# Filler matmuls on the tensor engine in the prologue and the main iteration

A Trainium2 kernel in raw Bass, reviewed for correctness before it was run.

## The reference

~~~python
import numpy as np
import jax
import jax.numpy as jnp
def _softmax(x, axis=-1):
    return jax.nn.softmax(x, axis=axis)
def _gelu(x):
    return jax.nn.gelu(x, approximate=True)
def _silu(x):
    return jax.nn.silu(x)
def _sigmoid(x):
    return jax.nn.sigmoid(x)
def _layernorm(x, axis=-1, eps=1e-05):
    m = jnp.mean(x, axis=axis, keepdims=True)
    v = jnp.var(x, axis=axis, keepdims=True)
    return (x - m) / jnp.sqrt(v + eps)
def _scatter_add(tgt, idx, src, axis=0):
    return tgt.at[idx].add(src)
def _segment_sum(src, seg, n):
    return jax.ops.segment_sum(src, seg, n)
kernel_name = 'mk_seq_preln_d1_jaxref_r8_f4f777'
def setup_inputs(seed: int=0):
    np.random.seed(seed)
    _w = jnp.asarray
    def _L0_attn_setup():
        import jax, jax.numpy as jnp
        import numpy as np
        import math
        D = 128
        H = 16
        HEAD_D = D // H
        T = 256
        B = 4
        key = jax.random.key(seed)
        k1, k2, k3 = jax.random.split(key, 3)
        x = jax.random.normal(k1, (B, T, D), dtype=jnp.float32)
        w_attn = jax.random.normal(k2, (D, D + 2 * HEAD_D), dtype=jnp.float32) * (1.0 / math.sqrt(D))
        w_proj = jax.random.normal(k3, (D, D), dtype=jnp.float32) * (1.0 / math.sqrt(D))
        return {'x': x, 'w_attn': w_attn, 'w_proj': w_proj}
    _L0_attn_in = _L0_attn_setup()
    def _L0_ffn_setup():
        import jax, jax.numpy as jnp
        import numpy as np
        DIM = 128
        HEADS = 8
        NUM_EXPERTS = 8192
        NUM_KEYS = 32
        DIM_KEY = 64
        TOPK = 16
        def _rmsnorm(v, g):
            scale = jnp.sqrt(jnp.asarray(v.shape[-1], v.dtype))
            n = jnp.maximum(jnp.linalg.norm(v, axis=-1, keepdims=True), 1e-12)
            return v / n * g * scale
        key = jax.random.key(seed)
        ks = jax.random.split(key, 6)
        B, N = (2, 64)
        x = jax.random.normal(ks[0], (B, N, DIM), dtype=jnp.float32)
        gamma = jnp.ones((DIM,), dtype=jnp.float32)
        wq = jax.random.normal(ks[1], (2 * HEADS * DIM_KEY, DIM), dtype=jnp.float32) * 0.02
        keys = jax.random.normal(ks[2], (HEADS, NUM_KEYS, 2, DIM_KEY), dtype=jnp.float32) * 0.02
        table_down = jax.random.normal(ks[3], (NUM_EXPERTS, DIM), dtype=jnp.float32) * 0.02
        table_up = jax.random.normal(ks[4], (NUM_EXPERTS, DIM), dtype=jnp.float32) * 0.02
        return {'x': x, 'gamma': gamma, 'wq': wq, 'keys': keys, 'table_down': table_down, 'table_up': table_up}
    _L0_ffn_in = _L0_ffn_setup()
    _d = {'L0_attn_x': _L0_attn_in['x'], 'L0_attn_w_attn': _L0_attn_in['w_attn'], 'L0_attn_w_proj': _L0_attn_in['w_proj'], 'L0_ffn_gamma': _L0_ffn_in['gamma'], 'L0_ffn_wq': _L0_ffn_in['wq'], 'L0_ffn_keys': _L0_ffn_in['keys'], 'L0_ffn_table_down': _L0_ffn_in['table_down'], 'L0_ffn_table_up': _L0_ffn_in['table_up']}
    _x0 = _d['L0_attn_x']
    _d['L0_attn_x'] = jax.random.normal(jax.random.fold_in(jax.random.key(seed), 1), (16, 256, 128), dtype=_x0.dtype)
    del _x0
    return _d
def reference(L0_attn_x, L0_attn_w_attn, L0_attn_w_proj, L0_ffn_gamma, L0_ffn_wq, L0_ffn_keys, L0_ffn_table_down, L0_ffn_table_up):
    def _L0_attn_ref(x, w_attn, w_proj):
        import jax, jax.numpy as jnp
        import numpy as np
        import math
        D = 128
        H = 16
        HEAD_D = D // H
        T = 256
        B = 4
        Bv, Tv, _ = x.shape
        qkv = x @ w_attn
        q = qkv[..., :D].reshape(Bv, Tv, H, HEAD_D).transpose(0, 2, 1, 3)
        k = qkv[..., D:D + HEAD_D]
        v = qkv[..., D + HEAD_D:]
        scale = 1.0 / math.sqrt(HEAD_D)
        att = jnp.einsum('bhqd,bkd->bhqk', q, k) * scale
        causal = jnp.tril(jnp.ones((Tv, Tv), dtype=bool))
        att = jnp.where(causal[None, None, :, :], att, -jnp.inf)
        att = jax.nn.softmax(att, axis=-1)
        y = jnp.einsum('bhqk,bkd->bhqd', att, v)
        y = y.transpose(0, 2, 1, 3).reshape(Bv, Tv, D)
        return y @ w_proj
    def _L0_ffn_ref(x, gamma, wq, keys, table_down, table_up):
        import jax, jax.numpy as jnp
        import numpy as np
        DIM = 128
        HEADS = 8
        NUM_EXPERTS = 8192
        NUM_KEYS = 32
        DIM_KEY = 64
        TOPK = 16
        def _rmsnorm(v, g):
            scale = jnp.sqrt(jnp.asarray(v.shape[-1], v.dtype))
            n = jnp.maximum(jnp.linalg.norm(v, axis=-1, keepdims=True), 1e-12)
            return v / n * g * scale
        B, N, D = x.shape
        xn = _rmsnorm(x, gamma)
        gate = xn
        q = gate @ wq.T
        q = q.reshape(B, N, 2, HEADS, DIM_KEY).transpose(2, 0, 1, 3, 4)
        sim = jnp.einsum('pbnhd,hkpd->pbnhk', q, keys)
        sx, ix = jax.lax.top_k(sim[0], TOPK)
        sy, iy = jax.lax.top_k(sim[1], TOPK)
        all_scores = (sx[..., :, None] + sy[..., None, :]).reshape(B, N, HEADS, TOPK * TOPK)
        all_indices = (ix[..., :, None] * NUM_KEYS + iy[..., None, :]).reshape(B, N, HEADS, TOPK * TOPK)
        scores, pk = jax.lax.top_k(all_scores, TOPK)
        indices = jnp.take_along_axis(all_indices, pk, axis=-1)
        wd = table_down[indices]
        wu = table_up[indices]
        h = jnp.einsum('bnd,bnhkd->bnhk', xn, wd)
        h = jax.nn.gelu(h, approximate=False) * jax.nn.softmax(scores, axis=-1)
        out = jnp.einsum('bnhk,bnhkd->bnd', h, wu)
        return out
    x = L0_attn_x
    x = x + _L0_attn_ref(_layernorm(x, axis=-1), L0_attn_w_attn, L0_attn_w_proj)
    x = x + _L0_ffn_ref(_layernorm(x, axis=-1), L0_ffn_gamma, L0_ffn_wq, L0_ffn_keys, L0_ffn_table_down, L0_ffn_table_up)
    return x
_drawn_inputs = setup_inputs
def setup_inputs(seed=0):
    import zlib
    import numpy as np
    out = dict(_drawn_inputs(seed))
    spreads = {'L0_ffn_gamma': (1.0, 0.6)}
    factors = {'L0_ffn_wq': 8.0, 'L0_ffn_keys': 8.0, 'L0_ffn_table_down': 8.0, 'L0_ffn_table_up': 8.0}
    for name, (base, spread) in spreads.items():
        noise = np.random.default_rng([zlib.crc32(name.encode()), seed]).standard_normal(out[name].shape)
        drawn = base * np.exp(spread * noise) if base else spread * noise
        out[name] = jnp.asarray(drawn.astype(out[name].dtype))
    for name, factor in factors.items():
        out[name] = (out[name] * factor).astype(out[name].dtype)
    return out
~~~

## The kernel before

This version passed the check below.

Parts that the change does not touch are left out, as marked.

~~~python
import concourse.bass as bass
from concourse import mybir
from contextlib import ExitStack
FP32 = mybir.dt.float32
BF16 = mybir.dt.bfloat16
FP16 = mybir.dt.float16
ALU = mybir.AluOpType
ACT = mybir.ActivationFunctionType
AX = mybir.AxisListType
P = 128
BATCHES, T, D = 16, 256, 128
TILES = T // P
H, HD = 16, 8
FH, KEYS, DK = 8, 32, 64
EXPERTS = KEYS * KEYS
CH = EXPERTS // P
TOPK = 16
LISTS = 2 * FH
LN_EPS = 1e-5
MASKED = -float(2 ** 100)
LOWEST = -3.0e38
SIM_PEAK = float(2 ** 15)
Q_PIECE = (0, 0, 0, 1, 1, 2)
K_PIECE = (0, 1, 2, 0, 1, 0)
STACK = len(Q_PIECE) * HD
PAIR_BLOCKS = ((0, 1, 16), (1, 1, 8), (2, 2, 5), (4, 4, 3), (8, 8, 1))
PAIRS = sum(na * nb for _, na, nb in PAIR_BLOCKS)
BANK = 512
MAX_STEPS = 12
BUFS = 3
# ... lines 31 to 34 left out
def build(nc, x, w_attn, w_proj, gamma, wq, keys, down, up, consts, out):
    ctx = ExitStack()
    with ctx:
        def sb(name, shape, dt=FP32):
            return ctx.enter_context(nc.sbuf_tensor(name, shape, dt))
        raised = {}
        def signal(name, per_batch=1):
            sem = ctx.enter_context(nc.semaphore(name))
# ... lines 43 to 48 left out
        q_scratch = nc.dram_tensor("q_scratch", (P, 3, T), BF16, kind="Internal").ap()
        SEL = P + 2 * BANK + T
# ... lines 51 to 55 left out
        ones_row = cb[0:1, P + 2 * BANK:SEL]
        ident_h = sb("ident_h", [P, P], FP16)
        sel = sb("sel", [P, EXPERTS], FP16)
        wa = sb("wa", [P, D + 2 * HD])
        wp = sb("wp", [P, D])
# ... lines 61 to 129 left out
        score = [ctx.enter_context(nc.psum_tensor(f"score{n}", [P, EXPERTS], FP32)) for n in range(BUFS)]
        att = [score[2][:, n * BANK:(n + 1) * BANK] for n in range(2)]
        misc = [ctx.enter_context(nc.psum_tensor(f"misc{n}", [P, BANK], FP32)) for n in range(2)]
# ... lines 133 to 189 left out
        KEY_STEPS = 3 * LISTS
        PAIR_STEPS = len(PAIR_BLOCKS) + 1 + 3 * FH + 1
# ... lines 192 to 211 left out
        def schedule(eng, prologue, iteration):
            prologue()
            iteration(0, d=False, f=True, a=True, m=True, p=True)
            with eng.Fori(1, BATCHES - 3) as i:
                iteration(i, d=True, f=True, a=True, m=True, p=True)
            iteration(BATCHES - 3, d=True, f=True, a=True, m=True, p=False)
            iteration(BATCHES - 2, d=True, f=True, a=True, m=False, p=False)
            iteration(BATCHES - 1, d=True, f=True, a=False, m=False, p=False)
            iteration(BATCHES, d=True, f=False, a=False, m=False, p=False)
        @block.sync
        def _(eng):
# ... lines 223 to 416 left out
        def _(eng):
            def xhat_back(b):
                eng.wait_ge(xhat_tp, every(xhat_tp, b))
                if later(b):
                    eng.wait_ge(v_made, at(v_made, b, 0))
                eng.activation(xhat_t[:, :], misc[0][:, 0:T], ACT.Copy).then_inc(xhat_t_made, 1)
            def qk_high_piece(b):
                eng.wait_ge(qk_made, every(qk_made, b))
                if later(b):
                    eng.wait_ge(stack_in, at(stack_in, b, 0))
                    eng.wait_ge(ahead_in, at(ahead_in, b, 0))
                    eng.wait_ge(scratch_in, at(scratch_in, b, 0))
                eng.activation(qk_piece[:, 0, :], misc[1][:, :], ACT.Copy).then_inc(qk_high, 1)
            def qk_middle_piece(b):
                eng.wait_ge(qk_rest_made, every(qk_rest_made, b))
                eng.activation(qk_piece[:, 1, :], qk_rest[:, :], ACT.Copy).then_inc(qk_middle, 1)
            def v_back(b):
                eng.wait_ge(v_made, every(v_made, b))
                if later(b):
                    eng.wait_ge(v_copied, at(v_copied, b, 0))
                eng.activation(v_next[:, :, :], misc[0][:, 0:TILES * HD].rearrange("p (j e) -> p j e", e=HD),
                               ACT.Copy).then_inc(v_next_made, 1)
            def copy_v(b):
# ... lines 440 to 458 left out
            def max_back(b):
                eng.wait_ge(max_tp, every(max_tp, b))
                if later(b):
                    eng.wait_ge(max_row_in, at(max_row_in, b, 0))
                eng.activation(max_t[:, :], misc[0][0:H * TILES, 0:P], ACT.Copy).then_inc(max_t_made, 1)
            def att_exp(b, u):
                if u == 0 and later(b):
# ... lines 466 to 482 left out
            def xn_back(b):
                eng.wait_ge(xn_tp, every(xn_tp, b))
                if later(b):
                    eng.wait_ge(hidden, at(hidden, b, 0))
                    eng.wait_ge(sim_made, at(sim_made, b, 0))
                eng.activation(xn_t[:, :], misc[0][:, 0:T], ACT.Copy).then_inc(xn_t_made, 1)
            def sim_back(b, j):
                eng.wait_ge(sim_made, at(sim_made, b, j + 1))
                if later(b):
                    eng.wait_ge(key_step, at(key_step, b, 0))
                    eng.wait_ge(sim_low, at(sim_low, b, 0))
                eng.activation(sim[:, j, :], misc[1 - j][:, :], ACT.Copy).then_inc(sim_kept, 1)
            def sim_high_piece(b, j):
                eng.wait_ge(sim_kept, at(sim_kept, b, j + 1))
# ... lines 497 to 500 left out
            def pieces_back(b, j):
# ... lines 502 to 504 left out
                eng.activation(pieces_t[:, j, :, :].rearrange("p h t -> p (h t)"),
                               misc[j][:, :].bitcast(FP16), ACT.Copy).then_inc(piece_t_made, 1)
            def activate(b, j):
                if j == 0:
# ... lines 509 to 632 left out
        def _(eng):
# ... lines 634 to 647 left out
            def qk_remainder(b):
                eng.wait_ge(qk_high, every(qk_high, b))
                eng.wait_ge(qk_made, every(qk_made, b))
                if later(b):
                    eng.wait_ge(qk_low, at(qk_low, b, 0))
                eng.tensor_tensor(qk_rest[:, :], misc[1][:, :], qk_piece[:, 0, :],
                                  ALU.subtract).then_inc(qk_rest_made, 1)
            def fold_max(b, first, last):
# ... lines 656 to 670 left out
                eng.tensor_reduce(neg_max[:, :, :], halves[4][:, :, :, :], AX.X, ALU.max,
                                  negate=True).then_inc(max_step, 1)
            def make_y(b):
                if later(b):
                    eng.wait_ge(proj_made, at(proj_made, b, 0))
                eng.wait_ge(av_made, every(av_made, b))
                eng.reciprocal(y_t[:, :], misc[0][:, T:2 * T]).then_inc(y_inverse, 1)
                eng.wait_ge(y_inverse, every(y_inverse, b))
                eng.tensor_tensor(y_t[:, :], misc[0][:, 0:T], y_t[:, :], ALU.mult).then_inc(y_t_made, 1)
            def make_x2(b):
                eng.wait_ge(proj_made, every(proj_made, b))
# ... lines 682 to 686 left out
                eng.tensor_tensor(x2[:, :, :].rearrange("p j d -> p (j d)"),
                                  xres[:, :, :].rearrange("p j d -> p (j d)"),
                                  misc[1][:, 0:TILES * D], ALU.add).then_inc(x2_made, 1)
                eng.wait_ge(x2_made, every(x2_made, b))
                if later(b):
# ... lines 692 to 725 left out
            def select_pairs(b, j):
# ... lines 727 to 736 left out
                eng.tensor_reduce(size[:, j, :], ends, AX.XY, ALU.add,
                                  apply_absolute_value=True).then_inc(pair_step, 1)
                n += len(PAIR_BLOCKS)
                value = held(eng, at(pair_step, b, n))
# ... lines 741 to 799 left out
            def finish(b):
# ... lines 801 to 809 left out
                eng.tensor_tensor(fin[:, :, :].rearrange("p j d -> p (j d)"),
                                  residual[:, :, :].rearrange("p j d -> p (j d)"),
                                  misc[1][:, 0:TILES * D], ALU.add).then_inc(fin_made, 1)
            def prologue():
                ln1(0)
                eng.wait_ge(consts_in, 16)
                eng.tensor_copy(cb[:, :], consts_f[:, 0:SEL]).then_inc(setup_dve, 1)
                eng.tensor_copy(ident_h[:, :], consts_f[:, 0:P]).then_inc(setup_dve, 1)
                eng.tensor_copy(sel[:, :], consts_f[:, SEL:SEL + EXPERTS]).then_inc(setup_dve, 1)
                qk_remainder(0)
                ln1(1)
# ... lines 821 to 846 left out
                    select_keys(i, 0)
                if d:
                    gate(i - 1, 0)
                if f:
                    select_keys(i, 1)
                    select_pairs(i, 0)
                if a:
                    make_y(i + 1)
                if d:
                    gate(i - 1, 1)
                if a:
                    make_x2(i + 1)
                if f:
                    select_pairs(i, 1)
                    sum_best(i, 0)
                if p:
                    ln1(i + 3)
                if f:
                    log_sum_exp(i, 0)
                if m:
                    fold_max(i + 2, 0, 6)
                if f:
                    sum_best(i, 1)
                    for h in range(4):
                        mask(i, 0, h)
                    log_sum_exp(i, 1)
                    mask(i, 0, 4)
                    mask(i, 0, 5)
                if p:
                    qk_remainder(i + 3)
                if f:
                    mask(i, 0, 6)
                    mask(i, 0, 7)
                    mask(i, 1, 0)
                    if not a:
                        mask(i, 1, 1)
                        add_late_head(1)
                    for h in range(1 if a else 2, FH):
                        mask(i, 1, h)
                        if not a:
                            add_late_head(h)
                        if d and h == 4:
                            finish(i - 1)
                elif d:
                    finish(i - 1)
            schedule(eng, prologue, iteration)
        @block.tensor
        def _(eng):
            def fold_keys():
                eng.wait_ge(weights_in, 6 * 16)
                for l in range(LISTS):
                    ins = eng.matmul(score[0][:, BANK + l * KEYS:BANK + (l + 1) * KEYS], wqs[:, l * D:(l + 1) * D],
                                     keyt[:, l * KEYS:(l + 1) * KEYS], start=True, stop=True)
                ins.then_inc(wkey_made, 1)
            def two_transposes(bank, src, sig):
                for j in range(TILES):
                    ins = eng.transpose(bank[:, j * P:(j + 1) * P], src[:, j, :], ident[:, :])
                ins.then_inc(sig, 1)
            def xhat_transpose(b, reader, of_batch):
                eng.wait_ge(xhat_made, every(xhat_made, b))
                eng.wait_ge(reader, every(reader, of_batch))
                two_transposes(misc[0], xhat, xhat_tp)
            def project_qkv(b, reader, of_batch):
                eng.wait_ge(xhat_t_made, every(xhat_t_made, b))
                eng.wait_ge(reader, every(reader, of_batch))
                eng.matmul(misc[1][:, 0:T], wa[:, 0:D], xhat_t[:, :], start=True, stop=True)
                eng.matmul(misc[1][:, T:2 * T], wa[:, 2 * HD:D + 2 * HD], xhat_t[:, :],
                           start=True, stop=True).then_inc(qk_made, 1)
                for j in range(TILES):
                    ins = eng.matmul(misc[0][:, j * HD:(j + 1) * HD], xhat_t[:, j * P:(j + 1) * P],
                                     wa[:, D + HD:D + 2 * HD], start=True, stop=True)
                ins.then_inc(v_made, 1)
            def scores_for_max(b, u):
                if u == 0:
                    if later(b):
                        eng.wait_ge(att_probs, at(att_probs, b, 0))
                    eng.wait_ge(ahead_in, every(ahead_in, b))
                elif u > 1:
                    eng.wait_ge(max_kept, at(max_kept, b, u - 1))
                bank = att[u % 2]
                nh, nk, h0, j = (4, P, 4 * u, 0) if u < 4 else (2, T, 2 * (u - 4), 1)
                for n in range(nh):
                    eng.matmul(bank[:, n * nk:(n + 1) * nk], q_ahead[:, h0 + n, j * P:(j + 1) * P],
                               k_ahead[:, 0:nk], start=n == 0, stop=False)
                late = bank[:, :].rearrange("p (n k) -> p n k", k=nk)[:, :, nk - P:nk]
                ins = eng.matmul(late, ident_bf, mask_q[:, 0:nh, :], start=False, stop=True)
                ins.then_inc(max_scores, 1)
            def max_transpose(b, reader, of_batch):
                eng.wait_ge(max_step, every(max_step, b))
                eng.wait_ge(reader, every(reader, of_batch))
                eng.transpose(misc[0][0:H * TILES, 0:P], neg_max[:, :, :].rearrange("p h j -> p (h j)"),
                              ident[:, :]).then_inc(max_tp, 1)
            def scores_for_probs(b, u):
                if u == 0:
                    eng.wait_ge(stack_in, every(stack_in, b))
                    eng.wait_ge(max_row_in, every(max_row_in, b))
                    if not later(b):
                        eng.wait_ge(ones_in, 16)
                    if isinstance(b, int) and b < 2:
                        eng.wait_ge(max_kept, every(max_kept, b))
                    else:
                        eng.wait_ge(prob_masked, at(prob_masked, b - 2, TILES * FH - 1))
                elif u > 1:
                    eng.wait_ge(att_probs, at(att_probs, b, u - 1))
                bank = att[u % 2]
                if u < 8:
                    nq, k, q = T, k_stack[:, 0:P], q_stack[:, 2 * u:2 * u + 2, :]
                else:
                    nq, k, q = P, k_stack[:, P:T], q_stack[:, 4 * (u - 8):4 * (u - 7), P:T]
                eng.matmul(bank[:, :], k, q, start=True, stop=False)
                early = bank[:, :].rearrange("p (n t) -> p n t", t=nq)[:, :, 0:P]
                eng.matmul(early, ident_bf, mask_t[:, 0:BANK // nq, :], start=False, stop=True).then_inc(att_scores, 1)
            def weigh_values(b, j, reader, of_batch):
                if j == 0:
                    eng.wait_ge(v_copied, every(v_copied, b))
                    eng.wait_ge(reader, every(reader, of_batch))
                    eng.wait_ge(att_probs, at(att_probs, b, 8))
                else:
                    eng.wait_ge(att_probs, every(att_probs, b))
                for m in range(4):
                    for n in range(2):
                        for g in range(4):
                            block = (one_blocks[:, :] if n else v_blocks[:, j, :])[:, 32 * m:32 * m + 32]
                            rows = misc[0][32 * g:32 * g + 32, n * T:(n + 1) * T]
                            if j == 0:
                                eng.matmul(rows, block, probs0[:, 4 * g + m, :], start=m + n == 0, stop=False)
                            else:
                                ins = eng.matmul(rows[:, P:T], block, probs1[:, 4 * g + m, :], start=False,
                                                 stop=m + n == 4)
                if j == 1:
                    ins.then_inc(av_made, 1)
            def project_y(b, reader, of_batch):
                eng.wait_ge(y_t_made, every(y_t_made, b))
                eng.wait_ge(reader, every(reader, of_batch))
                for j in range(TILES):
                    ins = eng.matmul(misc[1][:, j * D:(j + 1) * D], y_t[:, j * P:(j + 1) * P], wp[:, :],
                                     start=True, stop=True)
                ins.then_inc(proj_made, 1)
            def xn_transpose(b, reader, of_batch):
                eng.wait_ge(xn_made, every(xn_made, b))
                eng.wait_ge(reader, every(reader, of_batch))
                two_transposes(misc[0], xn, xn_tp)
            def key_scores(b, j, reader, of_batch):
                eng.wait_ge(reader, every(reader, of_batch))
                eng.wait_ge(xn_t_made, every(xn_t_made, b))
                eng.matmul(misc[1 - j][:, :], xn_t[:, j * P:(j + 1) * P], wkey[:, :],
                           start=True, stop=True).then_inc(sim_made, 1)
            def hidden_units(b, j):
                if later(b):
                    eng.wait_ge(gated, at(gated, b - 1, j + 1))
                for c in range(CH):
                    ins = eng.matmul(score[j][:, c * P:(c + 1) * P], wdt[:, c * P:(c + 1) * P],
                                     xn_t[:, j * P:(j + 1) * P], start=True, stop=True)
                ins.then_inc(hidden, 1)
            def piece_transposes(b, j, reader, of_batch):
                eng.wait_ge(sim_kept, every(sim_kept, b))
                eng.wait_ge(reader, every(reader, of_batch))
                eng.wait_ge(sim_low, at(sim_low, b, j + 1))
                dst = misc[j][:, :].bitcast(FP16)
                for h in range(FH):
                    ins = eng.transpose(dst[:, h * P:(h + 1) * P],
                                        pieces[:, j, h, :, :].rearrange("p s k -> p (s k)"), ident_h[:, :])
                ins.then_inc(piece_tp, 1)
            def pair_scores(b, j, h, a, m):
                g = j * FH + h
                if h == 0:
                    eng.wait_ge(piece_t_made, at(piece_t_made, b, j + 1))
                if g < 2:
                    eng.wait_ge(act_made, at(act_made, b, g + 1))
                elif g == 2 and m:
                    eng.wait_ge(max_kept, every(max_kept, b + 2))
                elif g == 2 and a:
                    eng.wait_ge(att_probs, every(att_probs, b + 1))
                elif g == 2:
                    eng.wait_ge(prob_masked, at(prob_masked, b - 1, TILES * FH - 1))
                else:
                    eng.wait_ge(prob_masked, at(prob_masked, b, g - 2))
                for half in range(2):
                    cols = slice(half * BANK, (half + 1) * BANK)
                    ins = eng.matmul(score[g % BUFS][:, cols], pieces_t[:, j, h, :], sel[:, cols],
                                     start=True, stop=True)
                ins.then_inc(scores_made, 1)
            def acc_transposes(b, j):
                eng.wait_ge(prob_masked, every(prob_masked, b))
                if j == 1 and isinstance(b, int) and b == BATCHES - 1:
                    eng.wait_ge(late_added, FH - 1)
                else:
                    eng.wait_ge(acc_added, at(acc_added, b, (FH - 1) * (j + 1)))
                for c in range(CH):
                    ins = eng.transpose(score[j][:, c * P:(c + 1) * P], acc[:, j, c * P:(c + 1) * P], ident[:, :])
                ins.then_inc(acc_tp, 1)
            def expert_output(b, j, chunks, reader, of_batch):
                if j == 0 and chunks[0] == 0:
                    eng.wait_ge(reader, every(reader, of_batch))
                eng.wait_ge(gated, at(gated, b, j + 1))
                for c in chunks:
                    ins = eng.matmul(misc[1][:, j * D:(j + 1) * D], gated_t[:, c, j * P:(j + 1) * P],
                                     wu[:, c, :], start=c == 0, stop=c == CH - 1)
                if chunks[-1] == CH - 1:
                    ins.then_inc(down_made, 1)
            def prologue():
                eng.wait_ge(ident_in, 16)
                xhat_transpose(0, setup_pool, 0)
                eng.wait_ge(wa_in, 16)
                project_qkv(0, xhat_t_made, 0)
                xhat_transpose(1, v_next_made, 0)
                eng.wait_ge(setup_dve, 3)
                for u in range(MAX_STEPS):
                    scores_for_max(0, u)
                project_qkv(1, qk_rest_made, 0)
                fold_keys()
                max_transpose(0, v_next_made, 1)
                eng.wait_ge(unit_step, 1)
                eng.matmul(score[0][:, 0:BANK], all_ones[:, :], wkey_sq[:, :], start=True,
                           stop=True).then_inc(norms_made, 1)
                for u in range(MAX_STEPS):
                    scores_for_probs(0, u)
                xhat_transpose(2, max_t_made, 0)
                weigh_values(0, 0, xhat_t_made, 2)
                weigh_values(0, 1, xhat_t_made, 2)
                for u in range(4):
                    scores_for_max(1, u)
                project_y(0, qk_rest_made, 1)
                eng.wait_ge(setup_done, 2)
                for u in range(4, MAX_STEPS):
                    scores_for_max(1, u)
                xn_transpose(0, y_t_made, 0)
                key_scores(0, 0, x2_made, 0)
                key_scores(0, 1, xn_t_made, 0)
                eng.wait_ge(sim_kept, every(sim_kept, 0))
                project_qkv(2, v_copied, 1)
                max_transpose(1, v_next_made, 2)
            def iteration(i, d, f, a, m, p):
                if a:
                    for u in range(6):
                        scores_for_probs(i + 1, u)
                if d:
                    acc_transposes(i - 1, 0)
                if a:
                    for u in range(6, 8):
                        scores_for_probs(i + 1, u)
                if f:
                    if isinstance(i, int) and i == BATCHES - 1:
                        piece_transposes(i, 0, sim_kept, i)
                    else:
                        piece_transposes(i, 0, max_t_made, i + 1)
                if a:
                    for u in range(8, 10):
                        scores_for_probs(i + 1, u)
                if f:
                    if isinstance(i, int) and i < 2:
                        piece_transposes(i, 1, qk_rest_made, i + 2)
                    else:
                        piece_transposes(i, 1, fin_made, i - 2)
                if a:
                    for u in range(10, MAX_STEPS):
                        scores_for_probs(i + 1, u)
                if m:
                    for u in range(6):
                        scores_for_max(i + 2, u)
                if a:
                    weigh_values(i + 1, 0, piece_t_made, i)
                    weigh_values(i + 1, 1, piece_t_made, i)
                if m:
                    for u in range(6, MAX_STEPS):
                        scores_for_max(i + 2, u)
                if d:
                    acc_transposes(i - 1, 1)
                if f:
                    hidden_units(i, 0)
                if a:
                    project_y(i + 1, piece_t_made, i)
                if f:
                    hidden_units(i, 1)
                if a:
                    xn_transpose(i + 1, y_t_made, i + 1)
                if f:
                    pair_scores(i, 0, 0, a, m)
                if a:
                    key_scores(i + 1, 0, x2_made, i + 1)
                    key_scores(i + 1, 1, xn_t_made, i + 1)
                if f:
                    pair_scores(i, 0, 1, a, m)
                    pair_scores(i, 0, 2, a, m)
                if p:
                    xhat_transpose(i + 3, sim_kept, i + 1)
                if f:
                    pair_scores(i, 0, 3, a, m)
                    pair_scores(i, 0, 4, a, m)
                if p:
                    project_qkv(i + 3, sim_kept, i + 1)
                if f:
                    for h in range(5, FH):
                        pair_scores(i, 0, h, a, m)
                if m:
                    if p:
                        max_transpose(i + 2, v_next_made, i + 3)
                    else:
                        max_transpose(i + 2, sim_kept, i + 1)
                if d:
                    if p:
                        reader, of_batch = qk_rest_made, i + 3
                    elif a:
                        reader, of_batch = sim_kept, i + 1
                    elif f:
                        reader, of_batch = piece_t_made, i
                    else:
                        reader, of_batch = fin_made, i - 2
                for n in range(4):
                    if f:
                        pair_scores(i, 1, n, a, m)
                    if d:
                        expert_output(i - 1, n // 2, range(4 * (n % 2), 4 * (n % 2) + 4), reader, of_batch)
                if f:
                    for h in range(4, FH):
                        pair_scores(i, 1, h, a, m)
            schedule(eng, prologue, iteration)
def constants():
    import numpy as np
    eye = np.eye(P, dtype=np.float32)
    q, k = np.arange(P)[:, None], np.arange(P)[None, :]
    tri = np.where(k > q, np.float32(MASKED), np.float32(0))
    masks = [np.tile(tri, (1, 4)), np.tile(tri.T, (1, 4))]
    pair = np.arange(EXPERTS)
    spread = np.concatenate([(np.arange(KEYS)[:, None] == pair // KEYS),
                             (np.arange(KEYS)[:, None] == pair % KEYS)]).astype(np.float32)
    return np.hstack([eye] + masks + [np.ones((P, T), np.float32), np.vstack([spread, spread])])
def kernel(L0_attn_x, L0_attn_w_attn, L0_attn_w_proj, L0_ffn_gamma, L0_ffn_wq, L0_ffn_keys,
           L0_ffn_table_down, L0_ffn_table_up):
    import numpy as np
    import concourse.bacc as bacc
    from concourse.bass_utils import run_bass_kernel_spmd
    arrays = {
        "x": np.asarray(L0_attn_x),
        "w_attn": np.asarray(L0_attn_w_attn),
        "w_proj": np.asarray(L0_attn_w_proj),
        "gamma": np.asarray(L0_ffn_gamma).reshape(D, 1),
        "wq": np.asarray(L0_ffn_wq).reshape(2, FH, DK, D).transpose(2, 1, 0, 3).reshape(DK, LISTS, D),
        "keys": np.asarray(L0_ffn_keys).transpose(3, 0, 2, 1).reshape(DK, LISTS * KEYS),
        "down": np.asarray(L0_ffn_table_down)[:EXPERTS].T,
        "up": np.asarray(L0_ffn_table_up)[:EXPERTS],
        "consts": constants(),
    }
    arrays = {n: np.ascontiguousarray(a) for n, a in arrays.items()}
    nc = bacc.Bacc("TRN2", target_bir_lowering=False, num_devices=1)
    args = [nc.dram_tensor(n, a.shape, mybir.dt.from_np(a.dtype), kind="ExternalInput").ap()
            for n, a in arrays.items()]
    out = nc.dram_tensor("out", (BATCHES, T, D), FP32, kind="ExternalOutput").ap()
    build(nc, *args, out)
    result = run_bass_kernel_spmd(nc, [arrays], core_ids=[0])
    return result.results[0]["out"]
~~~

## The change

The change aims to keep the tensor engine's clock up through stretches where it would otherwise wait for other engines. A helper `keep_busy` issues matmuls of `ident_h` against `sel` whose products nobody reads. They land in the upper half of `misc[0]`, which holds no live data at those points. Bursts go into the prologue, and groups of four follow the later `pair_scores` calls of each iteration that prepares a further batch.

~~~diff
--- before.py
+++ after.py
@@ -1043,20 +1043,25 @@
                     ins = eng.matmul(misc[1][:, j * D:(j + 1) * D], gated_t[:, c, j * P:(j + 1) * P],
                                      wu[:, c, :], start=c == 0, stop=c == CH - 1)
                 if chunks[-1] == CH - 1:
                     ins.then_inc(down_made, 1)
+            def keep_busy(count):
+                for _ in range(count):
+                    eng.matmul(misc[0][:, T:2 * T], ident_h[:, :], sel[:, 0:T], start=True, stop=True)
             def prologue():
                 eng.wait_ge(ident_in, 16)
                 xhat_transpose(0, setup_pool, 0)
                 eng.wait_ge(wa_in, 16)
                 project_qkv(0, xhat_t_made, 0)
                 xhat_transpose(1, v_next_made, 0)
                 eng.wait_ge(setup_dve, 3)
+                keep_busy(40)
                 for u in range(MAX_STEPS):
                     scores_for_max(0, u)
                 project_qkv(1, qk_rest_made, 0)
                 fold_keys()
                 max_transpose(0, v_next_made, 1)
+                keep_busy(16)
                 eng.wait_ge(unit_step, 1)
                 eng.matmul(score[0][:, 0:BANK], all_ones[:, :], wkey_sq[:, :], start=True,
                            stop=True).then_inc(norms_made, 1)
                 for u in range(MAX_STEPS):
@@ -1130,15 +1135,19 @@
                     pair_scores(i, 0, 2, a, m)
                 if p:
                     xhat_transpose(i + 3, sim_kept, i + 1)
                 if f:
-                    pair_scores(i, 0, 3, a, m)
-                    pair_scores(i, 0, 4, a, m)
+                    for h in range(3, 5):
+                        pair_scores(i, 0, h, a, m)
+                        if p:
+                            keep_busy(4)
                 if p:
                     project_qkv(i + 3, sim_kept, i + 1)
                 if f:
                     for h in range(5, FH):
                         pair_scores(i, 0, h, a, m)
+                        if p:
+                            keep_busy(4)
                 if m:
                     if p:
                         max_transpose(i + 2, v_next_made, i + 3)
                     else:
@@ -1159,8 +1168,10 @@
                         expert_output(i - 1, n // 2, range(4 * (n % 2), 4 * (n % 2) + 4), reader, of_batch)
                 if f:
                     for h in range(4, FH):
                         pair_scores(i, 1, h, a, m)
+                        if p:
+                            keep_busy(4)
             schedule(eng, prologue, iteration)
 def constants():
     import numpy as np
     eye = np.eye(P, dtype=np.float32)
~~~

## The check

The check is the build for the chip, then a run in the instruction-level simulator with its race detector on. The run must end, and the outputs must be finite and agree with the reference within bounds. The ways it can end:

A. it passes
B. a data race: two accesses to the same memory (SBUF, PSUM or DRAM) that nothing orders, a PSUM bank conflict among them
C. a semaphore race: a wait that different increments can meet, or an increment or clear that is not ordered with a wait and can change what the wait sees
D. deadlock or hang: instructions wait on each other for ever, whether the build finds the cycle, the simulator stops, or the run times out
E. NaN or inf turns up in an output or on the way
F. wrong values: finite, but they differ from the reference by more than the check allows
G. a read of memory that was never written or still holds another tile's data, or an access out of bounds
H. the build refuses the kernel: no space, an operand or instruction that the hardware rules do not allow, or a check of the builder such as low-precision accumulation
I. the chip stops the program with an error

## The review, before the run

**What the filler touches.** `keep_busy` writes `misc[0][:, T:2 * T]`, columns 256 to 511 on all 128 partitions. `misc[0]` is `[P, BANK]` in FP32, 512 × 4 = 2 KiB, so it is exactly one PSUM bank. The helper has no wait and no increment. Only the waits already on the tensor queue order it after other engines' earlier accesses.

**Live data in the upper half: safe.** Three uses fill columns 256–511.
- `weigh_values`: `make_y` drains it, and `xn_transpose(i + 1, y_t_made, i + 1)` waits for that.
- `key_scores(.., 1)`: `sim_back` drains it, and `xhat_transpose(i + 3, sim_kept, i + 1)` waits for that.
- `piece_transposes(.., 0)`: `weigh_values` waits for `piece_t_made`.

Every loop filler is under `if p` and comes after that `xhat_transpose`. Later writers of these columns are on the same in-order tensor queue. No bytes anyone needs are overwritten.

**Written bits: safe.** `start=True` clears the bits of the whole bank in the quadrants it writes. The only accumulation kept open across instructions in `misc[0]` is `weigh_values`, and no filler falls inside it. Cleared bits leave the data readable.

**Operands: safe.** `ident_h` is FP16 `[P, P]` and `sel[:, 0:T]` is FP16 `[P, 256]`. Both are written before `setup_dve` reaches 3, and `eng.wait_ge(setup_dve, 3)` precedes the first burst. N = 256 fits a bank.

**Semaphores: safe.** The filler adds no increment and no wait, so all counts and trip arithmetic stay as they were. It adds no edge that could close a cycle.

**Readers of the lower half of the same bank.** This is the place that deserves the least trust. The Trainium skill's PSUM page says two engines may not access one bank in one 32-partition quadrant at once. Disjoint columns do not help, and a tensor write against a ScalarE read counts. Guarding must therefore be per bank, not per address.

Prologue, tensor queue:
1. `xhat_transpose(1, v_next_made, 0)` writes `misc[0][:, 0:T]` and raises `xhat_tp`.
2. `eng.wait_ge(setup_dve, 3)` follows. Its three increments come from the vector queue's constant copies, which precede `ln1(1)`. The wait says nothing about ScalarE.
3. `keep_busy(40)` writes `misc[0]` at once.

On ScalarE, `xhat_back(1)` waits for the same `xhat_tp` and then reads `misc[0][:, 0:T]`. Its completion signal is `xhat_t_made`. The tensor queue first waits for batch 1's `xhat_t_made` in `project_qkv(1, qk_rest_made, 0)`, after the burst and all twelve `scores_for_max`. Nothing orders the forty writes with that read.

They are likely to overlap in time too. Forty 256-column matmuls take at least 40 × 107 ns, about 4.3 µs. The read takes a few hundred nanoseconds and becomes ready as the burst begins.

The second burst has the same shape. `max_transpose(0, v_next_made, 1)` raises `max_tp`, and `max_back` reads `misc[0][0:H * TILES, 0:P]`, which is quadrant 0. `keep_busy(16)` writes all four quadrants with no wait on `max_t_made`.

In the loop, fillers after heads 3 and 4 sit between `xhat_transpose` and the `xhat_t_made` wait in `project_qkv`. Fillers after heads 5 to 7 sit between `v_made` and the `v_next_made` wait in `max_transpose`. Those after heads 4 to 7 of the second tile follow `max_transpose`, and `max_t_made` is awaited only in the next iteration. The `prob_masked` waits in `pair_scores` might order some of these by accident, but the first burst has no such wait.

In the visible code the earlier version always took the last reader's semaphore before writing `misc[0]` again. The new helper is the only writer that skips this.

**Remaining doubt.** If the detector compared only byte ranges, columns 0–255 and 256–511 would not collide and the values would be right. A check that covers PSUM bank conflicts should report the first burst.

Chances: A 0.13, B 0.81, C 0.01, D 0.01, E 0.01, F 0.01, G 0.01, H 0.005, I 0.005.

Forecast: B.

## The result

The version failed with a data race.

~~~text
PsumBankConflict: PSUM bank conflict (core 0): Activation READ(misc0) and the earlier PE WRITE(misc0) both use PSUM bank 6, partitions 0-31, and nothing orders them: the earlier instruction is PE instruction #28 and engine Activation is only synchronized with PE instructions through #8. Two engines may not access one 2048-byte PSUM bank within the same 32-partition quadrant at the same time, reads included and whether or not their bytes overlap (here partitions 0-127 on PE and 0-127 on Activation): the bank is one single-ported RAM per partition and the hardware does not arbitrate. On trn2 the NEFF runs to completion and NRT reports TRAINIUM_NC_ERROR_TYPE_PSUM_COLLISION (NRT_EXEC_COMPLETED_WITH_ERR, code 1004), a colliding read can return corrupted data and a colliding Activation or DVE write is mostly dropped; measured for every pairing of a PE write, an Activation read or write and a DVE read or write in one block, clean across quadrants and across banks. Order the two with a semaphore wait, or put them on different banks. (neuron-cc's scheduler fences such pairs, in a pass concourse does not run; Tile serializes the accesses to each PSUM bank.)
Prior Instruction I-3467 :  PE Matmult out=[dt.float32@misc0_set+256:[[512, 128], [1, 256]]] in=[dt.float16@sel_set:[[1024, 128], [1, 256]], dt.float16@ident_h_set:[[128, 128], [1, 128]]] start_tensor_calc=True stop_tensor_calc=True tile_size=(128, 128) tile_position=(0, 0) 
Current Instruction I-758 : ACT Activation wait:S[v_made]>=1 out=[dt.float32@xhat_t_set:[[256, 128], [1, 256]]] in=[dt.float32@misc0_set:[[512, 128], [1, 256]], 0, 1, 0] func=ActivationFunctionType.Copy  update:S[xhat_t_made]++1
~~~

## The repair

A later version passed the same check. Against the failing version:

~~~diff
--- before.py
+++ after.py
@@ -1038,35 +1038,35 @@
             def expert_output(b, j, chunks, reader, of_batch):
                 if j == 0 and chunks[0] == 0:
                     eng.wait_ge(reader, every(reader, of_batch))
                 eng.wait_ge(gated, at(gated, b, j + 1))
                 for c in chunks:
                     ins = eng.matmul(misc[1][:, j * D:(j + 1) * D], gated_t[:, c, j * P:(j + 1) * P],
                                      wu[:, c, :], start=c == 0, stop=c == CH - 1)
                 if chunks[-1] == CH - 1:
                     ins.then_inc(down_made, 1)
-            def keep_busy(count):
+            def keep_busy(bank, count):
                 for _ in range(count):
-                    eng.matmul(misc[0][:, T:2 * T], ident_h[:, :], sel[:, 0:T], start=True, stop=True)
+                    eng.matmul(bank[:, 0:T], ident_h[:, :], sel[:, 0:T], start=True, stop=True)
             def prologue():
                 eng.wait_ge(ident_in, 16)
                 xhat_transpose(0, setup_pool, 0)
                 eng.wait_ge(wa_in, 16)
                 project_qkv(0, xhat_t_made, 0)
                 xhat_transpose(1, v_next_made, 0)
                 eng.wait_ge(setup_dve, 3)
-                keep_busy(40)
+                keep_busy(score[1], 40)
                 for u in range(MAX_STEPS):
                     scores_for_max(0, u)
                 project_qkv(1, qk_rest_made, 0)
                 fold_keys()
                 max_transpose(0, v_next_made, 1)
-                keep_busy(16)
+                keep_busy(score[1], 16)
                 eng.wait_ge(unit_step, 1)
                 eng.matmul(score[0][:, 0:BANK], all_ones[:, :], wkey_sq[:, :], start=True,
                            stop=True).then_inc(norms_made, 1)
                 for u in range(MAX_STEPS):
                     scores_for_probs(0, u)
                 xhat_transpose(2, max_t_made, 0)
                 weigh_values(0, 0, xhat_t_made, 2)
                 weigh_values(0, 1, xhat_t_made, 2)
                 for u in range(4):
@@ -1077,20 +1077,22 @@
                     scores_for_max(1, u)
                 xn_transpose(0, y_t_made, 0)
                 key_scores(0, 0, x2_made, 0)
                 key_scores(0, 1, xn_t_made, 0)
                 eng.wait_ge(sim_kept, every(sim_kept, 0))
                 project_qkv(2, v_copied, 1)
                 max_transpose(1, v_next_made, 2)
             def iteration(i, d, f, a, m, p):
                 if a:
+                    eng.wait_ge(max_t_made, every(max_t_made, i + 1))
                     for u in range(6):
                         scores_for_probs(i + 1, u)
+                        keep_busy(misc[0], 2)
                 if d:
                     acc_transposes(i - 1, 0)
                 if a:
                     for u in range(6, 8):
                         scores_for_probs(i + 1, u)
                 if f:
                     if isinstance(i, int) and i == BATCHES - 1:
                         piece_transposes(i, 0, sim_kept, i)
                     else:
@@ -1130,29 +1132,25 @@
                 if a:
                     key_scores(i + 1, 0, x2_made, i + 1)
                     key_scores(i + 1, 1, xn_t_made, i + 1)
                 if f:
                     pair_scores(i, 0, 1, a, m)
                     pair_scores(i, 0, 2, a, m)
                 if p:
                     xhat_transpose(i + 3, sim_kept, i + 1)
                 if f:
-                    for h in range(3, 5):
-                        pair_scores(i, 0, h, a, m)
-                        if p:
-                            keep_busy(4)
+                    pair_scores(i, 0, 3, a, m)
+                    pair_scores(i, 0, 4, a, m)
                 if p:
                     project_qkv(i + 3, sim_kept, i + 1)
                 if f:
                     for h in range(5, FH):
                         pair_scores(i, 0, h, a, m)
-                        if p:
-                            keep_busy(4)
                 if m:
                     if p:
                         max_transpose(i + 2, v_next_made, i + 3)
                     else:
                         max_transpose(i + 2, sim_kept, i + 1)
                 if d:
                     if p:
                         reader, of_batch = qk_rest_made, i + 3
                     elif a:
@@ -1160,23 +1158,25 @@
                     elif f:
                         reader, of_batch = piece_t_made, i
                     else:
                         reader, of_batch = fin_made, i - 2
                 for n in range(4):
                     if f:
                         pair_scores(i, 1, n, a, m)
                     if d:
                         expert_output(i - 1, n // 2, range(4 * (n % 2), 4 * (n % 2) + 4), reader, of_batch)
+                if m:
+                    eng.wait_ge(max_t_made, every(max_t_made, i + 2))
                 if f:
                     for h in range(4, FH):
                         pair_scores(i, 1, h, a, m)
-                        if p:
-                            keep_busy(4)
+                        if m:
+                            keep_busy(misc[0], 4)
             schedule(eng, prologue, iteration)
 def constants():
     import numpy as np
     eye = np.eye(P, dtype=np.float32)
     q, k = np.arange(P)[:, None], np.arange(P)[None, :]
     tri = np.where(k > q, np.float32(MASKED), np.float32(0))
     masks = [np.tile(tri, (1, 4)), np.tile(tri.T, (1, 4))]
     pair = np.arange(EXPERTS)
     spread = np.concatenate([(np.arange(KEYS)[:, None] == pair // KEYS),
~~~

## Which parts matter

Each of these was run through the same check:

- only the part of the repair at lines 1139 to 1142 (from `for h in range(3, 5):`) of the failing version: failed with a data race, as before
- only the part of the repair at lines 1148 to 1149 (from `if p:`) of the failing version: failed with a data race, as before

## Why

**The fault.** The helper writes `misc[0][:, T:2 * T]` with no wait of its own. `misc[0]` is `[P, BANK]` in FP32, 2048 bytes per partition, so both halves lie in one bank. In the prologue this write follows a transpose whose reader may still be at work.

**Order of events on the tensor queue:**
1. `xhat_transpose(1, v_next_made, 0)` writes columns 0 to 255 and raises `xhat_tp`.
2. `eng.wait_ge(setup_dve, 3)` waits only for constant copies on the vector queue. These come before `ln1(1)` there.
3. `keep_busy(40)` writes columns 256 to 511.

On ScalarE, `xhat_back(1)` is released by the same `xhat_tp` and reads `misc[0][:, 0:T]`. It raises `xhat_t_made`, which the tensor queue first awaits for batch 1 in `project_qkv(1, qk_rest_made, 0)`. That call comes after the burst and all twelve `scores_for_max`.

**Match with the tool message.** The reader waits for `S[v_made]>=1`, which fits `at(v_made, b, 0)` for `b` = 1. Its output is `xhat_t_set`. The writer reads `sel_set` and `ident_h_set` and writes `misc0_set+256`.

The instruction numbers fit if only matmuls and transposes are counted from one. Two transposes, four matmuls of `project_qkv(0, ...)` and two more transposes make eight. The fillers are then #9 to #48, and #28 is the twentieth. Activation is synchronized "through #8", the last transpose. This way of counting is an inference.

**What removes it.** `keep_busy(score[1], 40)`, with the new `bank` parameter, puts the burst in another PSUM tensor and so in other banks. This cures the conflict rather than hiding it. In the visible tensor code `score[1]` is first used by `hidden_units`, after the prologue. `keep_busy(score[1], 16)` does the same for the second burst. That burst had the same open pairing with `max_back(0)`, which reads partitions 0–31 of `misc[0]`.

In the loop, the fillers after heads 3 to 7 of the first tile are dropped. The fillers of the second tile stay in `misc[0]`, now behind `eng.wait_ge(max_t_made, every(max_t_made, i + 2))`. That waits for the last reader, so it is a real ordering.

**What is unrelated.** The fillers added after `scores_for_probs`, with their own `max_t_made` wait for `i + 1`, are new work. The change of the second-tile condition from `if p` to `if m` only widens where fillers run. Moving from `T:2 * T` to `0:T` has no bearing on a conflict decided by bank.

**The partial runs.** Dropping only the fillers after heads 3 and 4, or only those after heads 5 to 7, still failed with a data race. Neither is sufficient, as expected while the prologue burst remains. These runs do not show whether either removal is needed.

**Not settled.** The prologue change alone was not run. The loop sites were never reported on their own. The order of calls on ScalarE is left out, so the `prob_masked` waits in `pair_scores` might have ordered some of them by chance. Waiting for `xhat_t_made` of batch 1 before the first burst should also order the reported pair, provided nothing ahead of `xhat_back(1)` on ScalarE waits for the scores that follow the burst; that order is not shown, and this was not run.

## On a chip

Yes, it would do harm wherever the two accesses overlap in time: the Trainium skill's PSUM page reports that a tensor write at the same time as a ScalarE read in the same bank and quadrant raises `PSUM_COLLISION` (status 1004) without arbitration, even at disjoint columns, and mostly corrupts the read. Here that read fills `xhat_t` for batch 1, so later values could be wrong as well. This rests on that page and the tool message; this kernel was not run on a chip.

## The review in hindsight

The review was right in both cause and letter. The deciding step was to look past the columns to the bank and then ask which semaphore marks the end of the lower-half read. It found that `wait_ge(setup_dve, 3)` "says nothing about ScalarE", and that batch 1's `xhat_t_made` is awaited only "after the burst and all twelve `scores_for_max`". The tool names that same read and a filler write.

It also kept apart the question of whether live bytes are overwritten, which it closed as safe, from the question of whether the bank is shared in time. Stopping at the first question would have led to a forecast of a pass.

It left open whether the detector works by byte range; the message says it works by bank and quadrant. Its findings on the second burst and the loop fillers fit the repair, but no run isolates them. Its caution that `prob_masked` might order some loop sites is still unresolved.

## What to carry to other kernels

When a change adds PSUM writes whose results nobody reads, treat them like any other write. For each one, find the accesses by other engines to the same bank and 32-partition quadrant, before and after it, and the semaphore that orders each. Check too that no accumulation group is open there, because a matmul with `start=True` clears the written bits of the whole bank in the quadrants it writes. Free columns in a bank are not enough, because a tensor write and a ScalarE read there may not overlap in time even at disjoint addresses. This repair moves the prologue bursts to a different bank and puts a wait for the reader before the loop fillers.
